# A change to a kernel

A Trainium2 kernel in raw Bass. Each change is traced through the code before it is run; then its result is given, and at the end why.

## The inputs

The reference program's inputs, by name, type and shape:

~~~text
x: float32 [100000, 64]
src: int32 [25000]
dst: int32 [25000]
edge_attr_3: float32 [25000, 3]
edge_weight: float32 [25000]
L0_gnn_w_proj: float32 [4, 64, 64]
L0_gnn_radial_score: float32 [4, 64]
L0_gnn_tangential_score: float32 [4, 64]
L0_gnn_radial_distance_scale: float32 []
L0_gnn_w_out: float32 [64, 64]
L1_gnn_nb_W: float32 [3, 64, 64]
L1_gnn_nb_b: float32 [3, 64]
L1_gnn_self_W: float32 [3, 64, 64]
L1_gnn_self_b: float32 [3, 64]
L1_gnn_att1_W: float32 [3, 128, 64]
L1_gnn_att1_b: float32 [3, 64]
L1_gnn_att2_W: float32 [3, 64, 1]
L1_gnn_att2_b: float32 [3, 1]
~~~

## The kernel

This version passes the check below. Parts that the changes do not touch are left out, as marked.

~~~python
from contextlib import ExitStack
import numpy as np
import concourse.bass as bass
from concourse import mybir
F32 = mybir.dt.float32
BF16 = mybir.dt.bfloat16
I32 = mybir.dt.int32
ALU = mybir.AluOpType
ACT = mybir.ActivationFunctionType
AX = mybir.AxisListType
ds = bass.ds
P = 128
N, F = 100000, 64
E = 25000
HEADS, LAYERS = 4, 3
H8 = 2 * HEADS
GAMMA, ZETA = -0.45, 1.05
LN_EPS = 1e-5
TE = 126
CARRY = TE
T = 200
HT = T // 2
SLOTS = T * TE
C = 4
NCH = T // C
RING = 5
DEEP = 24
ROWF = 2 * F + 1
GRP = 5
NG = T // GRP
EP_ = 125
PAIRS_IN = 2 * 16 * T // RING
ROWS_IN = PAIRS_IN + 16 * T // RING
SORT = 32768
SW = SORT // P
HALF = N // 2
OFFSET = 1 << 23
FLIP = -2147483648 + 32767
NOWHERE = 2.0e6
FAR = 1.0e6
T1 = 196
SL1 = T1 * P
RB1 = SL1 // 256
NC1 = T1 // C
USE_DST, USE_PUT, USE_POS = 0, 1, 2
LOW = -1.0e38
HUGE = 3.4028234663852886e38
HC = 8
KC = T // HC
SCAN = KC * TE
RW = 8
DCH = 96
DB = NCH
DA = DCH - DB
TAILP = (N - P * RW * DCH) // (2 * RW)
assert P * RW * DCH + 2 * RW * TAILP == N
def build(nc, a, out):
    ctx = ExitStack()
    with ctx:
        def sb(name, shape, dt=F32):
            return ctx.enter_context(nc.sbuf_tensor(name, shape, dt))
        def sem(name):
            return ctx.enter_context(nc.semaphore(name))
        def dram(name, shape, dt=F32):
            return nc.dram_tensor(name, shape, dt, kind="Internal").ap()
        def at(ap, offset, pattern):
            return bass.AP(tensor=ap.tensor, offset=offset, ap=pattern)
        key_d = dram("keys", (2, SORT))
        e_d = dram("edge_rows", (E, ROWF))
        dstf_d = dram("dst_float", (E, 1))
        NTROW = 128 + T * 128 + 128
        node_d = dram("tile_nodes", (2, NTROW))
        flag_d = dram("tile_flags", (2, 2, T))
# ... lines 74 to 84 left out
        S = regs[:, :].bitcast(BF16).rearrange("p (t e) -> p t e", e=P)
# ... lines 86 to 91 left out
        KA, KB = b1[:, 0:512], b1[:, 512:1024]
        NI = b1[:, 1024:1536].bitcast(I32)
        NF = b1[:, 1536:2048]
        EI = b1[:, 2048:2560].bitcast(I32)
        T1t, T2t = b1[:, 2560:3072], b1[:, 3072:3584]
        SG = b1[:, 4352:4368]
        PI = b1[:, 4368:4369].bitcast(I32)
        PB = b1[:, 4369:4376].bitcast(I32)
        TR = b1[0:HT, 4400:4400 + 512].bitcast(I32)
# ... lines 101 to 105 left out
        ND = ndf[:, 0:254].rearrange("r (q j) -> r q j", j=127)
# ... lines 107 to 109 left out
        NE = b1[0:HT, 9080:9080 + 252].rearrange("r (q j) -> r q j", j=126)
        NLt = b1[0:HT, 9600:9602]
        FUt = b1[0:HT, 9602:9604]
        NX = ndf[0:RB1, 254:512]
        NXr = b2[0:RB1, 2000:2258]
        EX, EXr = b2[0:RB1, 2300:2556], b2[0:RB1, 2600:2856]
        NP, EP = b2[0:RB1, 2900:3158], b2[0:RB1, 3200:3456]
        SC, SN = b2[0:RB1, 3500:3756], b2[0:RB1, 3800:4056]
        FULL = b2[0:RB1, 4060:4061]
        N48 = b2[0:RB1, 4061:4062]
        SMB = b2[0:RB1, 4100:4228].bitcast(BF16)
        PIX = [b2[0:RB1, 4300 + k * RB1:4300 + (k + 1) * RB1] for k in range(2)]
        PADT = b1[0:1, 9700:9828]
        INIT = b1[0:100, 10000:11000]
        node = [sb("node0", [P, T])]
        scat_i = [sb(f"scat_i{o}", [P, n_], I32) for o, n_ in enumerate((T, T1))]
        own_i = sb("own_i", [P, T1], I32)
        far_i = sb("far_i", [P, T1], I32)
# ... lines 128 to 131 left out
        G = sb("G", [P, 2, C, 2, F])
        XC = sb("XC", [P, 2, C, 2, F])
        SQ = sb("SQ", [P, 2, C, 2, F])
        VS = sb("VS", [P, 2, C, F])
        TS = sb("TS", [P, 2, C, F])
# ... lines 137 to 141 left out
        GR = regs[:, 0:DEEP * 8 * F].rearrange("p (r c d f) -> p r c d f", c=C, d=2, f=F)
        ROW = b2[:, 6000:6000 + 2 * C * ROWF].rearrange("p (b c f) -> p b c f", b=2, f=ROWF)
        DT = [regs[0:F + 1, k * GRP * P:(k + 1) * GRP * P] for k in range(2)]
        SE = sb("SE", [P, T, 2])
        Zs = [t_[:, :, :, :, :].rearrange("p b c d f -> p (b c d f)").rearrange("p (c h f) -> p c h f", c=C, f=F) for t_ in (G, XC)]
        ZTs = [SQ[:, :, :, :, :].rearrange("p b c d f -> p (b c d f)"), den[:, 1024:2048]]
        LGP = regs[:, 9480:9480 + T * H8]
        BT = den[:, 3200:4000].rearrange("p (t h) -> p t h", h=HEADS)
        NB = [den[:, k * 512:(k + 1) * 512].rearrange("p (t e) -> p t e", e=P) for k in range(2)]
        STg = [den[:, 2048 + k * 512:2560 + k * 512].rearrange("p (t e) -> p t e", e=P) for k in range(2)]
        IDS = den[0:64, 0:SCAN + 2]
        SQn = den[0:64, 0:SCAN]
        SAME = regs[0:64, 0:SCAN + 1]
        NEG = regs[0:64, 3160:3160 + SCAN + 1]
        SL = regs[0:64, 6320:6320 + SCAN]
        SP_ = regs[0:64, 9480:9480 + SCAN]
# ... lines 158 to 160 left out
        FLS = den[0:F, 4000:4400].rearrange("f (t k) -> f t k", k=2)
        AF, AB, BF_, BB = [den[0:F, k * 200:(k + 1) * 200] for k in range(4)]
        CF = den[0:F, 1024:1424].rearrange("f (k t) -> f k t", k=2)
        CT = den[0:HT, 1424:1680].rearrange("r (q f) -> r q f", f=F)
        FLB = [sb(f"FLB{o}", [F, 2, T]) for o in range(1)]
# ... lines 166 to 170 left out
        TAB = regs[:, 9500:9884].bitcast(BF16).rearrange("p (k j) -> p k j", k=3)
        four = lambda ap: ap.rearrange("p c d f -> p (c d) f")
        LR = [[regs[:, 6400 + b * 768 + n_ * 256:6656 + b * 768 + n_ * 256].rearrange("p (k f) -> p k f", f=F) for n_ in range(3)] for b in range(2)]
# ... lines 174 to 177 left out
        QI = [regs[:, 11880 + k * T1:11880 + (k + 1) * T1].bitcast(I32) for k in range(3)]
        far_r = regs[:, 12468:12468 + T1]
        ER = regs[0:RB1, 12670:12798].bitcast(BF16).rearrange("r (q j) -> r q j", q=2)
        FT = [den[:, b * 256:(b + 1) * 256] for b in range(2)]
        F12 = [den[:, 512 + b * 512:1024 + b * 512] for b in range(2)]
        HH = [den[:, 1536 + b * 256:1792 + b * 256] for b in range(2)]
        RB = [XC[:, b, 0:2].rearrange("p c d f -> p (c d f)").bitcast(BF16) for b in range(2)]
        OH = [SQ[:, b, 0:2].rearrange("p c d f -> p (c d f)").bitcast(BF16) for b in range(2)]
        PICK = [den[:, 1024 + k * 256:1280 + k * 256] for k in range(C)]
        Z = [den[:, 2048 + b * 256:2304 + b * 256].rearrange("p (k f) -> p k f", f=F) for b in range(2)]
        MR, PF, PB_, MT, DEGR = [den[0:RB1, 2560 + k * 256:2816 + k * 256] for k in range(5)]
        B1, B2, CARF, CARB = [den[0:1, 3840 + k * 100:3840 + k * 100 + RB1] for k in range(4)]
        X2 = den[0:1, 4240:4242]
        SUM = [G[:, b, 0:2].rearrange("p c d f -> p (c d) f") for b in range(2)]
# ... lines 192 to 198 left out
        farf = sb("farf", [P, T1])
        steps = sb("steps", [P, 256])
        row_of = sb("row_of", [P, 1])
        perm_i = [perm0, VAL1[:, :].bitcast(I32)]
        posv = VAL0[:, :]
        smr = sb("smr", [RB1, 257])
        SWAP = sb("SWAP", [P, P])
# ... lines 206 to 218 left out
        bank = [ctx.enter_context(nc.psum_tensor(f"bank{i}", [P, 512], F32)) for i in range(8)]
        s = {}
        def signal(name):
            if name not in s:
                s[name] = sem(name)
            return s[name]
# ... lines 225 to 239 left out
        def staged(n, stages):
            for i in range(n + max(lag for lag, _ in stages)):
                for lag, fn in stages:
                    if 0 <= i - lag < n:
                        fn(i - lag)
        def flat8(t_, b):
            return t_[:, b].rearrange("p c d f -> p (c d f)")
        def pair_major(t_):
            return t_[:, 0:T1].rearrange("p (c h q) -> p q h c", q=2, h=2)
        def by_pair(t_):
            return t_.rearrange("p (q h) f -> p q h f", h=2)
        def by_half(t_):
            return t_.rearrange("p (h q) f -> p q h f", h=2)
        def early(c):
            return isinstance(c, int) and c < 2
        def tiles(c, shift=0):
            return slice(c * C + shift, c * C + shift + C) if isinstance(c, int) else ds(c * C + shift, C)
        def one(c, k):
            return slice(c * C + k, c * C + k + 1) if isinstance(c, int) else ds(c * C + k, 1)
        def bc(ap, n):
            return ap.unsqueeze(len(ap.shape)).broadcast_to([*ap.shape, n])
        ctx.enter_context(nc.allow_non_contiguous_dma(reason="columns of flags, biases and ends of tiles"))
        block = ctx.enter_context(nc.Block())
        def dense_rows(ap, c):
            if isinstance(c, int):
                return ap[0:P * RW * DCH, :].rearrange("(p c r) f -> c p r f", c=DCH, r=RW)[c]
            return ap[0:P * RW * DCH, :].rearrange("(p c r) f -> c p r f", c=DCH, r=RW)[ds(c, 1)].rearrange("o p r f -> (o p) r f")
        def dense_tail(ap, u):
            return ap[P * RW * DCH:N, :].rearrange("(p u r) f -> u p r f", u=2, r=RW)[u]
        dBuf = list(zip(dX, dC, dQ))
        assert all(len(range(k, DA + 2, 3)) == (DA + 2) // 3 for k in range(3))
        RUN_A, RUN_B = ("da", 0, 0), ("da", DA + 2, (DA + 2) // 3)
        LOOP_A, LOOP_B = ("dl", 0, 0), ("dl", DB, DB // 2)
        def dense_stores(k):
            return len(range(k, DA + 2, 3))
        def dense_first(v, tag, c, k, n, j, buf):
            X_, C_, _ = buf[k]
            v.wait_ge(signal(f"{tag[0]}_in{k}"), (j + (tag[2] + 1)) * 16)
            v.tensor_reduce(dstat[0:n, k, 0], X_[0:n], AX.X, ALU.add)
            v.drain()
            v.scalar_tensor_tensor(C_[0:n], dstat[0:n, k, 0].unsqueeze(2).broadcast_to([n, RW, F]), -1.0 / F,
                                   X_[0:n], ALU.mult, ALU.add).then_inc(signal(f"{tag[0]}_cen"), 1)
        def dense_second(v, tag, c, k, n, buf):
            v.wait_ge(signal(f"{tag[0]}_sq"), c + (tag[1] + 1))
            v.tensor_reduce(dstat[0:n, k, 1], buf[k][2][0:n], AX.X, ALU.add).then_inc(signal(f"{tag[0]}_var"), 1)
        def dense_third(v, tag, c, k, n, buf):
            X_, C_, _ = buf[k]
            v.wait_ge(signal(f"{tag[0]}_std"), c + (tag[1] + 1))
            v.reciprocal(dstat[0:n, k, 2], dstat[0:n, k, 2])
            v.drain()
            v.scalar_tensor_tensor(C_[0:n], C_[0:n], 0.0,
                                   dstat[0:n, k, 2].unsqueeze(2).broadcast_to([n, RW, F]), ALU.max, ALU.mult)
            v.drain()
            v.tensor_tensor(X_[0:n], X_[0:n], C_[0:n], ALU.add).then_inc(signal(f"{tag[0]}_done"), 1)
        def dense_square(s_, tag, c, k, n, buf):
            s_.wait_ge(signal(f"{tag[0]}_cen"), c + (tag[1] + 1))
            s_.activation(buf[k][2][0:n], buf[k][1][0:n], ACT.Square).then_inc(signal(f"{tag[0]}_sq"), 1)
        def dense_root(s_, tag, c, k, n, buf):
            s_.wait_ge(signal(f"{tag[0]}_var"), c + (tag[1] + 1))
            s_.activation(dstat[0:n, k, 2], dstat[0:n, k, 1], ACT.Sqrt, bias=eps_c[0:n, :], scale=1.0 / F).then_inc(signal(f"{tag[0]}_std"), 1)
        def dense_sp(sp, tag, src, dst):
            t_ = tag
            def load(c, k, j):
                if j is not None:
                    sp.wait_ge(signal(f"{t_[0]}_out{k}"), (j + t_[2]) * 16)
                if isinstance(c, int) and c >= DA:
                    sp.dma_start(dX[k][0:TAILP], dense_tail(src, c - DA)).then_inc(signal(f"{t_[0]}_in{k}"), 16)
                else:
                    sp.dma_start(dX[k], dense_rows(src, c)).then_inc(signal(f"{t_[0]}_in{k}"), 16)
            def store(c, k):
                sp.wait_ge(signal(f"{t_[0]}_done"), c + (t_[1] + 1))
                if isinstance(c, int) and c >= DA:
                    sp.dma_start(dense_tail(dst, c - DA), dX[k][0:TAILP]).then_inc(signal(f"{t_[0]}_out{k}"), 16)
                else:
                    sp.dma_start(dense_rows(dst, c), dX[k]).then_inc(signal(f"{t_[0]}_out{k}"), 16)
            for c in range(3):
# ... lines 316 to 327 left out
        def dense_dve(v, tag):
            t_, parts = tag, lambda c: P if not isinstance(c, int) or c < DA else TAILP
            dense_first(v, t_, 0, 0, P, 0, dBuf)
            dense_first(v, t_, 1, 1, P, 0, dBuf)
# ... lines 332 to 345 left out
        def dense_act(s_, tag):
            t_, parts = tag, lambda c: P if not isinstance(c, int) or c < DA else TAILP
            dense_square(s_, t_, 0, 0, P, dBuf)
            turns = (DA - 1) // 3
            with s_.Fori(0, turns) as j:
                for k in range(3):
                    dense_square(s_, t_, j * 3 + k + 1, (k + 1) % 3, P, dBuf)
                    dense_root(s_, t_, j * 3 + k, k, P, dBuf)
            for c in range(3 * turns, DA + 2):
                if c + 1 < DA + 2:
                    dense_square(s_, t_, c + 1, (c + 1) % 3, parts(c + 1), dBuf)
                dense_root(s_, t_, c, c % 3, parts(c), dBuf)
        def pairs_sp(sp):
            for c in range(NCH + 1):
                if c < NCH:
                    b = c % 2
                    if c >= 2:
                        sp.wait_ge(signal(f"dl_out{b}"), 16 * (c // 2))
                    sp.dma_start(dBuf[b][0], dense_rows(a["x"], c + DA)).then_inc(signal(f"dl_in{b}"), 16)
                if c:
                    e, b = c - 1, (c - 1) % 2
                    sp.wait_ge(signal("g_row"), e + 1)
                    sp.dma_start(at(e_d, e * C * ROWF, [[T * ROWF, EP_], [1, C * ROWF]]),
                                 ROW[0:EP_, b].rearrange("p c f -> p (c f)")).then_inc(signal(f"e_out{b}"), 16)
                    sp.wait_ge(signal("dl_done"), e + 1)
                    sp.dma_start(dense_rows(x1_d, e + DA), dBuf[b][0]).then_inc(signal(f"dl_out{b}"), 16)
            for b in range(2):
                sp.wait_ge(signal(f"dl_out{b}"), 16 * (NCH // 2))
        def norm_dve(v, tag, c, b, dtag, buf, rows):
            flat = lambda t_: t_[:, b].rearrange("p c d f -> p (c d) f")
            v.tensor_reduce(stat[:, b, 0], rows, AX.X, ALU.add)
            v.drain()
            v.scalar_tensor_tensor(flat(XC), bc(stat[:, b, 0], F), -1.0 / F, rows, ALU.mult, ALU.add).then_inc(signal(f"{tag}_cen"), 1)
            if c:
                dense_third(v, dtag, c - 1, 1 - b, P, buf)
            v.wait_ge(signal(f"{tag}_sq"), c + 1)
            v.tensor_reduce(stat[:, b, 1], flat(SQ), AX.X, ALU.add).then_inc(signal(f"{tag}_var"), 1)
            dense_first(v, dtag, c, b, P, c // 2, buf)
            v.wait_ge(signal(f"{tag}_std"), c + 1)
            v.reciprocal(stat[:, b, 2], stat[:, b, 2])
            v.drain()
            v.scalar_tensor_tensor(flat(XC), flat(XC), 0.0, bc(stat[:, b, 2], F), ALU.max, ALU.mult)
            v.drain()
        def norm_act(s_, tag, c, b, dtag, buf):
            if c:
                dense_root(s_, dtag, c - 1, 1 - b, P, buf)
            s_.wait_ge(signal(f"{tag}_cen"), c + 1)
            s_.activation(SQ[:, b], XC[:, b], ACT.Square).then_inc(signal(f"{tag}_sq"), 1)
            s_.wait_ge(signal(f"{tag}_var"), c + 1)
            s_.activation(stat[:, b, 2], stat[:, b, 1], ACT.Sqrt, bias=eps_c[:, :], scale=1.0 / F).then_inc(signal(f"{tag}_std"), 1)
            dense_square(s_, dtag, c, b, P, buf)
        def pair_need(c):
            return (32 * C) * (c // RING + 1)
        def rows_need(q):
            return PAIRS_IN + (16 * GRP) * (q // RING + 1)
        def pairs(ap):
            return ap.rearrange("p c f -> p (c f)")
        def build_S_sp(sp, tag, o):
            def step(c, b, j):
                if not early(c):
                    sp.wait_ge(signal(f"{tag}_made{b}"), j)
                off = 128 + c * 512
                src = node_d[o:o + 1, off:off + 512] if isinstance(c, int) else node_d[o:o + 1, ds(off, 512)]
                sp.dma_start(NB[b].rearrange("p t e -> p (t e)"), src.broadcast_to([P, 512])).then_inc(signal(f"{tag}_ids{b}"), 16)
            pipelined(sp, [(0, step)])
        def build_S_dve(v, tag, o):
            def step(c, b, j):
                v.wait_ge(signal(f"{tag}_ids{b}"), (j + 1) * 16)
                v.tensor_tensor(S[:, tiles(c), :], NB[b], bc(node[o][:, tiles(c)], P), ALU.is_equal).then_inc(signal(f"{tag}_made{b}"), 1)
            pipelined(v, [(0, step)])
            v.drain()
            v.tensor_copy(SE[:, :, :], S[:, :, TE:])
            v.drain().then_inc(signal(f"{tag}_S"), 1)
        def carry_dve(v, tag, i=0):
            nl, fu = FLB[0][:, 0, :], FLB[0][:, 1, :]
            m = T - 1
            v.wait_ge(signal(f"{tag}_fl_c"), NCH * (i + 1))
            v.tensor_tensor(AF, nl, fu, ALU.mult)
            v.tensor_tensor(AB[:, 0:m], nl[:, 0:m], fu[:, 1:T], ALU.mult)
            v.tensor_tensor(BF_[:, 0:m], nl[:, 0:m], FLS[:, 0:m, 1], ALU.mult)
            v.tensor_tensor(BB[:, 0:m], nl[:, 0:m], FLS[:, 1:T, 0], ALU.mult)
            v.memset(CF[:, :, :], 0.0)
            v.drain()
            v.tensor_tensor_scan(CF[:, 0, 1:T], AF[:, 0:m], BF_[:, 0:m], 0.0, ALU.mult, ALU.add)
            v.tensor_tensor_scan(CF[:, 1, 0:m][:, ::-1], AB[:, 0:m][:, ::-1], BB[:, 0:m][:, ::-1], 0.0, ALU.mult, ALU.add)
            v.drain().then_inc(signal(f"{tag}_carry"), 1)
            v.wait_ge(signal(f"{tag}_carry_t"), i + 1)
            v.tensor_copy(CT.rearrange("r q f -> r (q f)"), bank[0][0:HT, 0:256]).then_inc(signal(f"{tag}_carry"), 1)
        def carry_pe(pe, tag, i=0):
            pe.wait_ge(signal(f"{tag}_carry"), 2 * i + 1)
            for q in range(4):
                ins = pe.transpose(bank[0][0:HT, q * F:(q + 1) * F], CF[:, q // 2, (q % 2) * HT:(q % 2 + 1) * HT], ident[0:F, 0:F])
            ins.then_inc(signal(f"{tag}_carry_t"), 1)
        def carry_sp(sp, tag, big, i=0):
            sp.wait_ge(signal(f"{tag}_carry"), 2 * i + 2)
            for q in range(4):
                sp.dma_start(big[CARRY + q // 2:CARRY + q // 2 + 1, (q % 2) * HT:(q % 2 + 1) * HT, :], CT[:, q, :]).then_inc(signal(f"{tag}_carried"), 16)
        def L0_sp(sp):
            for h in range(H8):
# ... lines 445 to 448 left out
                sp.dma_start(IDS[rows, SCAN + 1:SCAN + 2], at(node_d, 128 + KC * 128, [[KC * 128, HC], [1, 1]])).then_inc(signal("scan_ids"), 16)
            for n_ in range(2):
                sp.wait_ge(signal("ends_up"), n_ + 1)
                sp.dma_start(crow[0:1, 0:320], ccol[0:64, 0:5]).then_inc(signal("ends_row"), 16)
                sp.wait_ge(signal("carry_row"), n_ + 1)
                sp.dma_start(ccol[0:64, 5:7], carr[0:1, 0:128]).then_inc(signal("carry_col"), 16)
            sp.dma_start(FLB[0][:, :, :], at(flag_d, 0, [[0, F], [1, 2 * T]])).then_inc(signal("flags"), 16)
            sp.wait_ge(signal("alpha_out"), 4)
            build_S_sp(sp, "s0", 0)
            carry_sp(sp, "m", big1)
        def L0_pool(g, top):
            def step(c, b, j):
                g.wait_ge(signal("n_rows"), c + 1)
                g.sem_inc(signal("turn"), 1)
                for k in range(C):
                    g.indirect_dma_start(x1_d, bass.IndirectOffsetOnAxis(ap=idx_s[:, b, k:k + 1], axis=0), G[:, b, k, 0, :], None,
                                         bounds_check=top, oob_is_err=False).then_inc(signal(f"n_out{b}"), 16)
            pipelined(g, [(0, step)])
            for b in range(2):
                g.wait_ge(signal(f"n_out{b}"), 16 * C * (NCH // 2))
            g.sem_inc(signal("x1_fixed"), 1)
        def segment_ends(v, data, op0, op1, first, mask):
            v.tensor_tensor_scan(SP_, mask[:, 0:SCAN], data, first, op0, op1)
            v.tensor_tensor_scan(SQn[:, ::-1], mask[:, 1:SCAN + 1][:, ::-1], data[:, ::-1], first, op0, op1)
            v.drain()
            v.tensor_copy(ccol[0:64, 0:1], SP_[:, SCAN - 1:SCAN])
            v.tensor_copy(ccol[0:64, 1:2], SQn[:, 0:1]).then_inc(signal("ends_up"), 1)
        def row_carry(v, n_, is_max):
            R = crow[0:1, 0:320].rearrange("o (q k) -> o q k", k=5)
            last, frst, lp, ln_, full = [R[:, :, k] for k in range(5)]
            m = 63
            A_, B_ = carr[0:1, 128:192], carr[0:1, 192:256]
            A2_, B2_ = carr[0:1, 256:320], carr[0:1, 320:384]
            O = carr[0:1, 0:128].rearrange("o (q k) -> o q k", k=2)
            first = LOW if is_max else 0.0
            v.wait_ge(signal("ends_row"), 16 * (n_ + 1))
            v.memset(O, first)
            v.tensor_tensor(A_[:, 0:m], lp[:, 1:64], full[:, 0:m], ALU.mult)
            v.tensor_tensor(A2_[:, 0:m], ln_[:, 0:m], full[:, 1:64], ALU.mult)
            if is_max:
# ... lines 489 to 495 left out
                op0, op1 = ALU.add, ALU.max
            else:
                v.tensor_tensor(B_[:, 0:m], lp[:, 1:64], last[:, 0:m], ALU.mult)
                v.tensor_tensor(B2_[:, 0:m], ln_[:, 0:m], frst[:, 1:64], ALU.mult)
# ... lines 500 to 503 left out
            v.drain().then_inc(signal("carry_row"), 1)
            v.wait_ge(signal("carry_col"), 16 * (n_ + 1))
        def L0_dve(v):
            v.wait_ge(signal("e_in"), 16 * 3)
            for c in range(NCH):
                b = c % 2
                v.wait_ge(signal(f"ring{c % RING}"), pair_need(c))
                rows = GR[:, c % DEEP]
                norm_dve(v, "g", c, b, LOOP_A, dBuf, rows.rearrange("p c d f -> p (c d) f"))
# ... lines 513 to 555 left out
            for q in range(4):
                n_ = min(8, KC - 8 * q)
                v.wait_ge(signal("sm_back"), q + 1)
                B = bank[4 + q % 2][0:TE, 0:n_ * 64].rearrange("p (k r h c) -> p k r h c", r=2, h=HEADS, c=HC)
# ... lines 560 to 567 left out
            def weigh(c, b, j):
                if not early(c):
                    v.wait_ge(signal("m_tp"), c - 1)
                v.tensor_tensor(Zs[b], big1[:, tiles(c), :].unsqueeze(2).broadcast_to([P, C, HEADS, F]),
                                bc(BT[:, tiles(c), :], F), ALU.mult).then_inc(signal("m_z"), 1)
# ... lines 573 to 575 left out
            def guard(c, b, j):
                v.wait_ge(signal("n_sum"), c + 1)
                x_ = bank[b][:, 0:C * F]
                hi, lo = pairs(VS[:, b]), SQ[:, b].rearrange("p c d f -> p (c d f)")[:, 0:C * F]
                v.tensor_scalar(hi, x_, 0.0, HUGE, ALU.max, ALU.min)
                v.tensor_scalar(lo, x_, 0.0, -HUGE, ALU.min, ALU.max)
                v.drain()
                v.tensor_tensor(hi, hi, lo, ALU.add).then_inc(signal("n_safe"), 1)
            def renew(c, b, j):
                v.wait_ge(signal("n_proj"), c + 1)
                if not early(c):
                    v.wait_ge(signal(f"n_out{b}"), j * (16 * C))
                v.tensor_tensor(G[:, b, :, 0, :], bank[4 + b][:, 0:C * F].rearrange("p (c f) -> p c f", f=F), big2[:, tiles(c), :], ALU.add)
                v.tensor_copy(idx_s[:, b, :], scat_i[0][:, tiles(c)])
                v.drain().then_inc(signal("n_rows"), 1)
            pipelined(v, [(0, guard), (2, renew)])
        def L0_act(s_):
# ... lines 593 to 597 left out
            def rows_t(q):
                b = q % 2
                s_.wait_ge(signal("d_tp"), q + 1)
                if q >= 2:
                    s_.wait_ge(signal("d_lg"), q - 1)
                s_.activation(DT[b][:, 0:3 * P], bank[2 * b][0:F + 1, 0:3 * P], ACT.Copy)
                s_.activation(DT[b][:, 3 * P:5 * P], bank[2 * b + 1][0:F + 1, 0:2 * P], ACT.Copy).then_inc(signal("d_ev"), 1)
            def logits(q):
                s_.wait_ge(signal("d_lg"), q + 1)
                s_.activation(LGPk[:, q % GRP * GRP:(q % GRP + 1) * GRP, :, q // GRP],
                              bank[4 + q % 2][:, 0:GRP * H8].rearrange("p (k h) -> p k h", h=H8), ACT.Copy).then_inc(signal("lg_ready"), 1)
            LGPk = LGP.rearrange("p (k h c) -> p k h c", k=KC, h=H8)
            staged(NG, [(0, rows_t), (1, logits)])
            SLk = SL.rearrange("q (k e) -> q k e", e=TE)
            for q in range(7):
                n_ = min(4, KC - 4 * q)
                s_.wait_ge(signal("sm_t"), q + 1)
                s_.activation(SLk[:, 4 * q:4 * q + n_, :], bank[q % 2][0:64, 0:n_ * P].rearrange("q (k e) -> q k e", e=P)[:, :, 0:TE], ACT.Copy).then_inc(signal("sm_in"), 1)
            s_.wait_ge(signal("sm_sub"), 1)
            s_.activation(SL, SL, ACT.Exp).then_inc(signal("sm_exp"), 1)
            def out_t(c, b, j):
                s_.wait_ge(signal("m_tp"), c + 1)
                s_.activation(ZTs[b][:, 0:512], bank[2 * b][:, :], ACT.Copy)
                s_.activation(ZTs[b][:, 512:1024], bank[2 * b + 1][:, :], ACT.Copy).then_inc(signal("m_ev"), 1)
            def out_v(c, b, j):
                s_.wait_ge(signal("m_mm"), c + 1)
                s_.activation(pairs(VS[:, b]), bank[4 + b][:, 0:C * F], ACT.Copy, scale=1.0 / HEADS).then_inc(signal("m_v"), 1)
                s_.activation(big1[:, tiles(c), :], bank[4 + b][:, 0:C * F].rearrange("p (c f) -> p c f", f=F), ACT.Copy, scale=1.0 / HEADS)
            pipelined(s_, [(0, out_t), (1, out_v), (2, lambda c, b, j: ends_act(s_, "m", c, b, j))])
            def widen(c, b, j):
                if not early(c):
                    s_.wait_ge(signal("n_sum"), c - 1)
                    s_.sem_inc(signal("turn"), 1)
                s_.activation(STg[b], S[:, tiles(c), :], ACT.Copy).then_inc(signal("n_st"), 1)
            def out_g(c, b, j):
                s_.wait_ge(signal("n_tp"), c + 1)
                s_.activation(pairs(TS[:, b]), bank[2 + b][:, 0:C * F], ACT.Copy).then_inc(signal("n_gt"), 1)
            s_.wait_ge(signal("m_carry_t"), 1)
            pipelined(s_, [(0, widen), (1, out_g)])
        def ends_act(s_, tag, c, b, j, base=0):
            s_.wait_ge(signal(f"{tag}_fl"), c + (base + 1))
            s_.sem_inc(signal("turn"), 1)
            s_.activation(FLS[:, tiles(c), :], bank[6 + b][0:F, 0:2 * C].rearrange("f (c k) -> f c k", k=2), ACT.Copy).then_inc(signal(f"{tag}_fl_c"), 1)
        def ends_pe(pe, tag, ready, c, b, j, base=0, base2=0):
            pe.wait_ge(signal(ready), c + (base + 1))
            if not early(c):
                pe.wait_ge(signal(f"{tag}_fl_c"), c + (base2 - 1))
            pe.sem_inc(signal("turn"), 1)
            for k in range(C):
                ins = pe.matmul(bank[6 + b][0:F, 2 * k:2 * k + 2], VS[:, b, k, :], SE[:, one(c, k), :].rearrange("p o k -> p (o k)"), start=True, stop=True)
            ins.then_inc(signal(f"{tag}_fl"), 1)
        def L0_pe(pe):
            def turn(q):
                b = q % 2
                pe.wait_ge(signal(f"ring{q % RING}"), rows_need(q))
                if q >= 2:
                    pe.wait_ge(signal("d_ev"), q - 1)
                for k in range(GRP):
                    ins = pe.transpose(bank[2 * b + k // 3][0:F + 1, (k % 3) * P:(k % 3 + 1) * P], big[:, q * GRP + k, 0:F + 1], ident[:, :])
                ins.then_inc(signal("d_tp"), 1)
            def score(q):
                b = q % 2
                pe.wait_ge(signal("d_ev"), q + 1)
                if q >= 2:
                    pe.wait_ge(signal("lg_ready"), q - 1)
                for k in range(GRP):
                    ins = pe.matmul(bank[4 + b][:, k * H8:(k + 1) * H8], DT[b][:, k * P:(k + 1) * P], A2[0:F + 1, :], start=True, stop=True)
                ins.then_inc(signal("d_lg"), 1)
# ... lines 666 to 685 left out
            def turn_z(c, b, j):
                pe.wait_ge(signal("m_z"), c + 1)
                for q in range(2):
                    for k in range(C):
                        ins = pe.transpose(bank[2 * b + q][:, k * P:(k + 1) * P], Zs[b][:, k, 2 * q:2 * q + 2, :].rearrange("p h f -> p (h f)"), ident[:, :])
                ins.then_inc(signal("m_tp"), 1)
            def project(c, b, j):
                pe.wait_ge(signal("m_ev"), c + 1)
                for k in range(C):
                    for q in range(2):
                        ins = pe.matmul(bank[4 + b][:, k * F:(k + 1) * F], ZTs[b][:, q * 512 + k * P:q * 512 + (k + 1) * P], wm[:, q, :],
                                        start=(q == 0), stop=(q == 1))
                ins.then_inc(signal("m_mm"), 1)
# ... lines 699 to 701 left out
            def total(c, b, j):
                pe.wait_ge(signal("n_st"), c + 1)
                for k in range(C):
                    ins = pe.matmul(bank[b][:, k * F:(k + 1) * F], STg[b][:, k, :], big1[:, one(c, k), :].rearrange("p o f -> p (o f)"), start=True, stop=True)
                ins.then_inc(signal("n_sum"), 1)
            def turn_g(c, b, j):
                pe.wait_ge(signal("n_safe"), c + 1)
                for q in range(C // 2):
                    ins = pe.transpose(bank[2 + b][:, q * P:(q + 1) * P], pairs(VS[:, b, 2 * q:2 * q + 2, :]), ident[:, :])
                ins.then_inc(signal("n_tp"), 1)
            def out_proj(c, b, j):
                pe.wait_ge(signal("n_gt"), c + 1)
                if not early(c):
                    pe.wait_ge(signal("n_rows"), c - 1)
                for q in range(C // 2):
                    ins = pe.matmul(bank[4 + b][:, q * P:(q + 1) * P], pairs(TS[:, b, 2 * q:2 * q + 2, :]), wo[:, :], start=True, stop=True)
                ins.then_inc(signal("n_proj"), 1)
            pe.wait_ge(signal("m_carried"), 16 * 4)
            pipelined(pe, [(0, total), (1, turn_g), (2, out_proj)])
        def order1_tiles_sp(sp):
            sp.wait_ge(signal("decoded1"), 1)
            sp.dma_start(at(same_d, 0, [[256, RB1], [1, 256]]), SMB).then_inc(signal("flags1"), 16)
            sp.dma_start(cross_d, smr[48:49, 256:257]).then_inc(signal("flags1"), 16)
        def ring_need(use, i):
            k = i % RING
            return ROWS_IN + (16 * C) * (use * len(range(k, NC1, RING)) + i // RING + 1)
        def ahead(g, use, order, issue):
            for i, c in enumerate(order):
                landed = signal(f"ring{i % RING}")
                if i >= RING:
                    g.wait_ge(landed, ring_need(use, i - RING))
                for u in range(C * c, C * c + C):
                    issue(u).then_inc(landed, 16)
        def ahead_done(eng, use):
            for k in range(RING):
                eng.wait_ge(signal(f"ring{k}"), ROWS_IN + (16 * C) * ((use + 1) * len(range(k, NC1, RING))))
        FORWARD, REVERSED = list(range(NC1)), list(range(NC1))[::-1]
        def order_of(l):
            return REVERSED if l else FORWARD
        def half_need(b, l, i):
            return 16 * (l * len(range(b, NC1, 2)) + i // 2 + 1)
        def L1_pool(g, top):
            ahead(g, USE_POS, FORWARD, lambda u: g.indirect_dma_start(
                DCc[:, u:u + 1], None, pos_d, bass.IndirectOffsetOnAxis(ap=far_i[:, u:u + 1], axis=0), bounds_check=top, oob_is_err=False))
            ahead_done(g, USE_POS)
            g.sem_inc(signal("pos_in"), 1)
            for c in range(NC1):
# ... lines 749 to 751 left out
                for k in range(C):
                    for d, ix in enumerate((own_i, far_i)):
                        grp, u = d * C + k, tile_of(c, k)
                        g.indirect_dma_start(G[:, b, grp // 2, grp % 2, :], None, x1_d, bass.IndirectOffsetOnAxis(ap=ix[:, u:u + 1], axis=0),
                                             bounds_check=top, oob_is_err=False).then_inc(signal(f"h_in{b}"), 16)
            g.wait_ge(signal("pos_split"), 1)
            for c in range(NC1):
# ... lines 759 to 765 left out
            for c in range(NC1):
                b = c % 2
                g.wait_ge(signal("q2_fin"), c + 1)
                for k in range(C):
                    u = tile_of(c, k)
                    g.indirect_dma_start(out, bass.IndirectOffsetOnAxis(ap=scat_i[1][:, u:u + 1], axis=0), SUM[b][:, k, :], None,
                                         bounds_check=top, oob_is_err=False).then_inc(signal(f"f_out{b}"), 16)
            for b in range(2):
                g.wait_ge(signal(f"f_out{b}"), 16 * C * len(range(b, NC1, 2)))
        def sums_of(ap, c):
            return ap[C * P * c:C * P * (c + 1), :].rearrange("(k e) f -> e k f", e=P)
        def tile_of(c, grp):
            return C * c + 2 * (grp % 2) + grp // 2
        def L1_sp(sp):
# ... lines 780 to 810 left out
            for l in range(LAYERS):
                def spread(c, l=l):
                    b = c % 2
                    if l or c >= 2:
                        sp.wait_ge(signal("o_hot"), l * NC1 + c - 1)
                    sp.dma_start(RB[b], row_d[:, C * P * c:C * P * (c + 1)].broadcast_to([P, C * P])).then_inc(signal(f"o_ids{b}"), 16)
                def store(c, l=l):
                    sp.wait_ge(signal("q_out"), l * NC1 + c + 1)
                    sp.dma_start(sums_of(xt_d[l], c), TS[:, c % 2]).then_inc(signal(f"q_stored{c % 2}"), 16)
                def load(c):
                    b = c % 3
                    if c >= 3:
                        sp.wait_ge(signal("q2_fin"), c - 2)
                    sp.dma_start(LR[b][0].rearrange("p k f -> p (k f)"), base_d[c]).then_inc(signal(f"q2_ld{b}"), 16)
                    for n_ in range(2):
                        sp.dma_start(LR[b][1 + n_], sums_of(xt_d[n_], c)).then_inc(signal(f"q2_ld{b}"), 16)
                if l < 2:
                    staged(NC1, [(0, spread), (5, store)])
                    for b in range(2):
                        sp.wait_ge(signal(f"q_stored{b}"), 16 * len(range(b, NC1, 2)) * (l + 1))
                    sp.sem_inc(signal("table"), 1)
                else:
                    for b in range(2):
                        sp.wait_ge(signal(f"h_stored{b}"), 16 * len(range(b, NC1, 2)))
                    staged(NC1, [(0, spread), (2, load)])
        def L1_dve(v):
# ... lines 837 to 883 left out
            for l in range(LAYERS):
                rowsum_dve(v, l)
                aggregate_dve(v, l)
                if l < 2:
                    v.wait_ge(signal("s_bt"), NC1 * (l + 1))
                    for c in REVERSED:
                        lo, hi = 2 * P * c, 2 * P * (c + 1)
                        v.drain()
                        v.tensor_tensor_scan(ownT[:, lo:hi][:, ::-1], sameB[:, lo + 1:hi + 1][:, ::-1], ownT[:, lo:hi][:, ::-1],
                                             ownT[:, hi:hi + 1] if c < NC1 - 1 else 0.0, ALU.mult, ALU.max).then_inc(signal("h_own"), 1)
        def rowsum_dve(v, l):
            v.wait_ge(signal("r_sig"), l + 1)
# ... lines 896 to 899 left out
            def both(i0, i1):
                v.tensor_tensor_scan(PF, smr[:, 0:256], MT, i0, ALU.mult, ALU.add)
                v.tensor_tensor_scan(PB_[:, ::-1], smr[:, 1:257][:, ::-1], MT[:, ::-1], i1, ALU.mult, ALU.add)
                return v.drain()
# ... lines 904 to 948 left out
        def aggregate_dve(v, l):
            def hot(c):
                v.wait_ge(signal(f"o_ids{c % 2}"), half_need(c % 2, l, c))
                if c >= 2:
                    v.wait_ge(signal("o_mm"), l * NC1 + c - 1)
                v.tensor_scalar(OH[c % 2], RB[c % 2], row_of[:, 0:1], None, ALU.is_equal).then_inc(signal("o_hot"), 1)
# ... lines 955 to 967 left out
            def scan(c):
                lo, hi = 2 * P * c, 2 * P * (c + 1)
                if c:
                    v.wait_ge(signal("s_scan"), l * NC1 + c)
                v.wait_ge(signal("z_t"), l * NC1 + c + 1)
                v.tensor_tensor_scan(ownT[:, lo:hi], sameB[:, lo:hi], bank[c % 2][:, 0:256], ownT[:, lo - 1:lo] if c else 0.0, ALU.mult, ALU.add).then_inc(signal("s_scan"), 1)
                if c == NC1 - 1:
                    v.drain().then_inc(signal("s_last"), 1)
                    v.wait_ge(signal("s_swap"), l + 1)
                    v.scalar_tensor_tensor(ownT[:, hi - 1:hi], bank[6][:, 480:481], crossB[:, 0:1], ownT[:, hi - 1:hi], ALU.mult, ALU.add)
                    v.drain().then_inc(signal("s_last"), 1)
            def final(c):
                b, d = c % 2, c % 3
                v.wait_ge(signal(f"q2_ld{d}"), 48 * (c // 3 + 1))
                v.tensor_tensor(LR[d][1], LR[d][1], LR[d][2], ALU.add)
                v.wait_ge(signal("s_bt"), l * NC1 + c + 1)
                if c >= 2:
                    v.wait_ge(signal(f"f_out{b}"), 16 * C * (c // 2))
                v.tensor_tensor(SUM[b], bank[6 + b][:, 0:256].rearrange("p (k f) -> p k f", f=F), LR[d][0], ALU.add)
                v.drain()
                v.tensor_tensor(by_pair(SUM[b]), by_pair(SUM[b]), by_half(LR[d][1]), ALU.add).then_inc(signal("q2_fin"), 1)
# ... lines 989 to 993 left out
                def fill(i, l=l, order=order):
                    c, b = order[i], i % 2
                    if l == 0:
                        norm_act(s_, "h", c, b, LOOP_B, bBuf)
                        s_.wait_ge(signal("h_xc"), c + 1)
                        s_.activation(far[:, C * c:C * c + C, :].rearrange("p k f -> p (k f)"), flat8(XC, b)[:, 256:512], ACT.Copy).then_inc(signal("h_cc"), 1)
                    s_.wait_ge(signal("h_t"), l * NC1 + i + 1)
                    if l == 0:
                        s_.activation(ownT[:, 256 * c:256 * c + 256], bank[b][:, 0:256], ACT.Copy)
                    s_.activation(FT[b], bank[b][:, 256:512], ACT.Copy).then_inc(signal("h_e1"), 1)
                def e2(i, l=l):
                    b = i % 2
                    s_.wait_ge(signal("h_m1"), l * NC1 + i + 1)
                    s_.activation(F12[b][:, 0:256], bank[2 + b][:, 0:256], ACT.Relu, bias=bias1[:, 0, l:l + 1])
                    s_.activation(F12[b][:, 256:512], bank[2 + b][:, 256:512], ACT.Relu, bias=bias1[:, 1, l:l + 1]).then_inc(signal("h_e2"), 1)
                def e3(i, l=l):
                    b = i % 2
                    s_.wait_ge(signal("h_m2"), l * NC1 + i + 1)
                    if l or i >= 2:
                        s_.wait_ge(signal("h_m3"), l * NC1 + i - 1)
                    s_.activation(HH[b], bank[4 + b][:, 0:256], ACT.Relu, bias=bias2[:, l:l + 1]).then_inc(signal("h_e3"), 1)
# ... lines 1015 to 1024 left out
                def rows(c, l=l):
                    b = c % 2
                    s_.wait_ge(signal("s_bt"), l * NC1 + c + 1)
                    if l or c >= 2:
                        s_.wait_ge(signal(f"q_stored{b}"), half_need(b, l, c) - 16)
                    s_.activation(by_half(TS[:, b]), by_pair(bank[6 + b][:, 0:256].rearrange("p (k f) -> p k f", f=F)), ACT.Copy).then_inc(signal("q_out"), 1)
                if l < 2:
                    staged(NC1, [(0, rows)])
        def L1_pe(pe):
# ... lines 1034 to 1038 left out
            for l in range(LAYERS):
                order = order_of(l)
                def turn(i, l=l, order=order):
# ... lines 1042 to 1048 left out
                    else:
                        pe.wait_ge(signal(f"ring{i % RING}"), ring_need(USE_POS + l, i))
                        for q in range(2):
                            ins = pe.transpose(bank[b][:, (2 + q) * P:(3 + q) * P], far[:, C * c + 2 * q:C * c + 2 * q + 2, :].rearrange("p h f -> p (h f)"), ident[:, :])
                    ins.then_inc(signal("h_t"), 1)
                def m1(i, l=l, order=order):
                    c, b = order[i], i % 2
                    pe.wait_ge(signal("h_e1"), l * NC1 + i + 1)
                    if l:
                        pe.wait_ge(signal("h_own"), (l - 1) * NC1 + i + 1)
                    if l or i >= 2:
                        pe.wait_ge(signal("h_e2"), l * NC1 + i - 1)
                    pe.matmul(bank[2 + b][:, 0:256], wb[:, 0, l, :], ownT[:, 256 * c:256 * c + 256], start=True, stop=True)
                    pe.matmul(bank[2 + b][:, 256:512], wb[:, 1, l, :], FT[b], start=True, stop=True).then_inc(signal("h_m1"), 1)
                def m2(i, l=l):
                    b = i % 2
                    pe.wait_ge(signal("h_e2"), l * NC1 + i + 1)
                    if l or i >= 2:
                        pe.wait_ge(signal("h_e3"), l * NC1 + i - 1)
                    pe.matmul(bank[4 + b][:, 0:256], at1[:, 0, l, :], F12[b][:, 0:256], start=True, stop=False)
                    pe.matmul(bank[4 + b][:, 0:256], at1[:, 1, l, :], F12[b][:, 256:512], start=False, stop=True).then_inc(signal("h_m2"), 1)
                def m3(i, l=l, order=order):
                    c = order[i]
                    pe.wait_ge(signal("h_e3"), l * NC1 + i + 1)
                    pe.matmul(bank[6][0:RB1, 0:256], at2[:, l, 48 - c:48 - c + RB1], HH[i % 2], start=(i == 0), stop=(i == NC1 - 1)).then_inc(signal("h_m3"), 1)
# ... lines 1074 to 1086 left out
                def bring(c, l=l):
                    b = c % 2
                    pe.wait_ge(signal("o_hot"), l * NC1 + c + 1)
                    if c >= 2:
                        pe.wait_ge(signal("o_val"), l * NC1 + c - 1)
                    for k in range(C):
                        for part in range(3):
                            ins = pe.matmul(bank[2 + 2 * b + k // 2][:, (k % 2) * 256:(k % 2) * 256 + 256], OH[b][0:RB1 + 1, k * P:(k + 1) * P],
                                            TAB[0:RB1 + 1, part, :], start=(part == 0), stop=(part == 2))
                    ins.then_inc(signal("o_mm"), 1)
                def turn_z(c, l=l):
                    b = c % 2
                    pe.wait_ge(signal("z_done"), l * NC1 + c + 1)
                    if c >= 2:
                        pe.wait_ge(signal("s_scan"), l * NC1 + c - 1)
                    for q in range(2):
                        ins = pe.transpose(bank[b][:, q * P:(q + 1) * P], Z[b][:, 2 * q:2 * q + 2, :].rearrange("p h f -> p (h f)"), ident[:, :])
                    ins.then_inc(signal("z_t"), 1)
# ... lines 1105 to 1120 left out
        def _(sp):
# ... lines 1122 to 1143 left out
            sp.wait_ge(signal("floats_made"), 1)
            sp.dma_start(dstf_d[0:full * SW, :].rearrange("(p j) w -> p (j w)", j=SW), NF[0:full, 0:SW]).then_inc(signal("tables_out"), 16)
            sp.dma_start(dstf_d[full * SW:E, :].rearrange("(p j) w -> p (j w)", p=1), NF[full:full + 1, 0:part]).then_inc(signal("tables_out"), 16)
            sp.dma_start(pos_d.rearrange("(p j) w -> p (j w)", p=100), INIT).then_inc(signal("tables_out"), 16)
            sp.wait_ge(signal("sorted"), 1)
# ... lines 1149 to 1168 left out
        def _(v):
# ... lines 1170 to 1209 left out
            def exchange(cur, oth, d):
                x = cur.rearrange("p (g t d) -> p g t d", t=2, d=d)
                y = oth.rearrange("p (g t d) -> p g t d", t=2, d=d)
                v.drain()
                v.tensor_tensor(y[:, :, 0, :], x[:, :, 0, :], x[:, :, 1, :], ALU.min)
                v.tensor_tensor(y[:, :, 1, :], x[:, :, 0, :], x[:, :, 1, :], ALU.max)
                return oth, cur
# ... lines 1217 to 1304 left out
            v.wait_ge(signal("tiles_turned"), 2)
            halves = lambda b_: b_[:, 0:T1].rearrange("p (q h c) -> p q h c", q=2, h=2)
            v.tensor_scalar(pair_major(own_i), halves(bank[5]), float(N - 1), None, ALU.min)
            v.tensor_copy(pair_major(scat_i[1]), halves(bank[3]))
            v.tensor_copy(pair_major(perm_i[1]), halves(bank[4]))
            flags = [bank[5][0:1, 200 + k * RB1:200 + (k + 1) * RB1] for k in range(3)]
            v.tensor_copy(link[:, :], flags[0])
# ... lines 1312 to 1333 left out
        def _(s_):
            s_.wait_ge(signal("scores_t"), 1)
            s_.activation(wT, bank[6][0:F, :], ACT.Copy).then_inc(signal("scores_c"), 1)
            s_.wait_ge(signal("scores_t"), 2)
            s_.activation(A2[0:F, :], bank[7][0:F, 0:H8], ACT.Copy).then_inc(signal("scores_c"), 1)
            L0_act(s_)
            L1_act(s_)
        @block.tensor
        def _(pe):
# ... lines 1343 to 1363 left out
            for o_, t_, r_ in ((bank[3][0:RB1, 0:258], NX, NXr), (bank[4][0:RB1, 0:256], EX, EXr)):
                pe.matmul(o_, PIX[0], t_, start=True, stop=False)
                ins = pe.matmul(o_, PIX[1], r_, start=False, stop=True)
            ins.then_inc(signal("laid1"), 1)
            pe.wait_ge(signal("decoded"), 1)
            for n_, t_ in enumerate((NTt, SIt, Et)):
                for h in range(2):
                    ins = pe.transpose(bank[n_][:, h * HT:(h + 1) * HT], t_[:, h, :], ident[0:HT, 0:HT])
            ins.then_inc(signal("tiles_turned"), 1)
            pe.wait_ge(signal("decoded1"), 1)
            for n_, t_ in enumerate((SC, EP, NP[:, 1:257])):
                for q in range(2):
                    pe.transpose(bank[3 + n_][:, q * RB1:(q + 1) * RB1], t_[:, q * P:(q + 1) * P], ident[0:RB1, 0:RB1])
            for n_, t_ in enumerate((smr[:, 0:1], FULL, smr[:, 256:257])):
                ins = pe.matmul(bank[5][0:1, 200 + n_ * RB1:200 + (n_ + 1) * RB1], t_, ident[0:RB1, 0:RB1], start=True, stop=True)
            ins.then_inc(signal("tiles_turned"), 1)
            L0_pe(pe)
            L1_pe(pe)
        @block.gpsimd
        def _(g):
            top = g.to_reg(N - 1)
            for o in range(2):
                g.iota(EI[:, o * SW:(o + 1) * SW], [[1, SW]], base=0, channel_multiplier=SW)
            g.iota(PI, [[0, 1]], base=0, channel_multiplier=1)
            g.iota(posn, [[P, T1]], base=0, channel_multiplier=1)
            g.iota(stepn, [[1, 256]], base=0, channel_multiplier=0)
            g.memset(ident[:, :], 0.0)
            g.memset(SWAP[:, :], 0.0)
            for k in range(2):
                g.memset(PIX[k], 0.0)
            g.drain()
            g.tensor_copy(posv, posn)
            g.tensor_copy(steps[:, :], stepn)
            g.affine_select(ident[:, :], ident[:, :], [[-1, P]], ALU.not_equal, 1.0, base=0, channel_multiplier=1)
            g.affine_select(SWAP[:, 0:F], SWAP[:, 0:F], [[-1, F]], ALU.not_equal, 1.0, base=-F, channel_multiplier=1)
            g.affine_select(SWAP[:, F:P], SWAP[:, F:P], [[-1, F]], ALU.not_equal, 1.0, base=0, channel_multiplier=1)
            g.affine_select(PIX[0][:, 0:49], PIX[0][:, 0:49], [[-1, 49]], ALU.not_equal, 1.0, base=0, channel_multiplier=1)
            g.affine_select(PIX[1], PIX[1], [[1, RB1]], ALU.not_equal, 1.0, base=-146, channel_multiplier=1)
            g.drain().then_inc(signal("iotas"), 1)
            g.wait_ge(signal("e_in"), 16 * 3)
            for c in range(NCH):
                landed = signal(f"ring{c % RING}")
                if c >= RING:
                    g.wait_ge(landed, pair_need(c - RING))
                if c >= DEEP:
                    g.wait_ge(signal("g_row"), c - DEEP + 1)
                for k in range(C):
                    for d in range(2):
                        g.indirect_dma_start(GR[:, c % DEEP, k, d, :], None, a["x"],
                                             bass.IndirectOffsetOnAxis(ap=by_e[d][:, c * C + k:c * C + k + 1], axis=0),
                                             bounds_check=top, oob_is_err=False).then_inc(landed, 16)
            g.wait_ge(signal("indices_ready"), 1)
            g.wait_ge(signal("tables_out"), 16 * 3)
            g.wait_ge(signal("nodes_out"), 16 * 5)
            g.wait_ge(signal("flags1"), 32)
            for b in range(2):
                g.wait_ge(signal(f"e_out{b}"), 16 * (NCH // 2))
            for q in range(NG):
                landed = signal(f"ring{q % RING}")
                if q >= RING:
                    g.wait_ge(landed, rows_need(q - RING))
                for t in range(q * GRP, (q + 1) * GRP):
                    g.indirect_dma_start(big[:, t, :], None, e_d, bass.IndirectOffsetOnAxis(ap=perm0[:, t:t + 1], axis=0),
                                         bounds_check=top, oob_is_err=False).then_inc(landed, 16)
            for k in range(RING):
                g.wait_ge(signal(f"ring{k}"), ROWS_IN)
            ahead(g, USE_DST, FORWARD, lambda u: g.indirect_dma_start(
                farf[:, u:u + 1], None, dstf_d, bass.IndirectOffsetOnAxis(ap=perm_i[1][:, u:u + 1], axis=0), bounds_check=top, oob_is_err=False))
            ahead(g, USE_PUT, FORWARD, lambda u: g.indirect_dma_start(
                pos_d, bass.IndirectOffsetOnAxis(ap=scat_i[1][:, u:u + 1], axis=0), posv[:, u:u + 1], None, bounds_check=top, oob_is_err=False))
            ahead_done(g, USE_PUT)
            g.tensor_copy(far_i[:, :], farf[:, :])
            g.drain()
            L0_pool(g, top)
            L1_pool(g, top)
mid_side, end_side = [], []
_INS = ["x", "src", "dst", "edge_weight", "L0_gnn_w_proj", "L0_gnn_radial_score", "L0_gnn_tangential_score",
        "L0_gnn_radial_distance_scale", "L0_gnn_w_out", "L1_gnn_nb_W", "L1_gnn_nb_b", "L1_gnn_self_W",
        "L1_gnn_self_b", "L1_gnn_att1_W", "L1_gnn_att1_b", "L1_gnn_att2_W", "L1_gnn_att2_b"]
def kernel(**inputs):
    import concourse.bacc as bacc
    from concourse.bass_utils import run_bass_kernel_spmd
    nc = bacc.Bacc("TRN2", target_bir_lowering=False, num_devices=1)
    arrays, a = {}, {}
    for name in _INS:
        value = np.ascontiguousarray(inputs[name])
        if value.ndim == 0:
            value = value.reshape(1)
        arrays["in_" + name] = value
        a[name] = nc.dram_tensor("in_" + name, value.shape, mybir.dt.from_np(value.dtype), kind="ExternalInput").ap()
    out = nc.dram_tensor("out_0", (N, F), F32, kind="ExternalOutput").ap()
    del mid_side[:], end_side[:]
    build(nc, a, out)
    r = run_bass_kernel_spmd(nc, [arrays], core_ids=[0])
    return r.results[0]["out_0"]
~~~

## The check

Each version is built for the chip and then run in the instruction-level simulator with its race detector on. The run must end, and the outputs must be finite and agree with the reference within bounds. A version can fail by a data race, a semaphore race, a deadlock, NaN or inf, wrong values, a read of memory that it has not written, or a refusal by the build. The simulator fills memory that was never written with NaN and refuses most reads of bytes that still belong to an earlier tile.

## Change 1, to the kernel above

~~~diff
--- before.py
+++ after.py
@@ -31,6 +31,7 @@
 EP_ = 125
 PAIRS_IN = 2 * 16 * T // RING
 ROWS_IN = PAIRS_IN + 16 * T // RING
+FIRST = 10
 SORT = 32768
 SW = SORT // P
 HALF = N // 2
@@ -396,8 +397,10 @@
             dense_square(s_, dtag, c, b, P, buf)
         def pair_need(c):
             return (32 * C) * (c // RING + 1)
+        def first_in(k, n_=FIRST):
+            return PAIRS_IN + (16 * C) * len(range(k, n_, RING))
         def rows_need(q):
-            return PAIRS_IN + (16 * GRP) * (q // RING + 1)
+            return first_in(q % RING) + (16 * GRP) * (q // RING + 1)
         def pairs(ap):
             return ap.rearrange("p c f -> p (c f)")
         def build_S_sp(sp, tag, o):
@@ -1414,6 +1417,19 @@
                                              bounds_check=top, oob_is_err=False).then_inc(landed, 16)
             g.wait_ge(signal("indices_ready"), 1)
             g.wait_ge(signal("tables_out"), 16 * 3)
+            def fetch_dst(c0, c1):
+                for c in range(c0, c1):
+                    landed = signal(f"ring{c % RING}")
+                    if c - c0 >= RING:
+                        g.wait_ge(landed, first_in(c % RING, c - RING + 1) if c0 == 0 else ring_need(USE_DST, c - RING))
+                    for u in range(C * c, C * c + C):
+                        g.indirect_dma_start(farf[:, u:u + 1], None, dstf_d, bass.IndirectOffsetOnAxis(ap=perm_i[1][:, u:u + 1], axis=0),
+                                             bounds_check=top, oob_is_err=False).then_inc(landed, 16)
+            for k in range(RING):
+                g.wait_ge(signal(f"ring{k}"), PAIRS_IN)
+            fetch_dst(0, FIRST)
+            for k in range(RING):
+                g.wait_ge(signal(f"ring{k}"), first_in(k))
             g.wait_ge(signal("nodes_out"), 16 * 5)
             g.wait_ge(signal("flags1"), 32)
             for b in range(2):
@@ -1427,8 +1443,7 @@
                                          bounds_check=top, oob_is_err=False).then_inc(landed, 16)
             for k in range(RING):
                 g.wait_ge(signal(f"ring{k}"), ROWS_IN)
-            ahead(g, USE_DST, FORWARD, lambda u: g.indirect_dma_start(
-                farf[:, u:u + 1], None, dstf_d, bass.IndirectOffsetOnAxis(ap=perm_i[1][:, u:u + 1], axis=0), bounds_check=top, oob_is_err=False))
+            fetch_dst(FIRST, NC1)
             ahead(g, USE_PUT, FORWARD, lambda u: g.indirect_dma_start(
                 pos_d, bass.IndirectOffsetOnAxis(ap=scat_i[1][:, u:u + 1], axis=0), posv[:, u:u + 1], None, bounds_check=top, oob_is_err=False))
             ahead_done(g, USE_PUT)
~~~

### Trace

1. The hunks in diff order.
 - Constants: `FIRST = 10` is new. `ROWS_IN` keeps its text.
 - Helpers: `first_in(k, n_)` is new, and `rows_need(q)` now starts from `first_in(q % RING)` instead of `PAIRS_IN`. This touches the thresholds on `ring0` to `ring4` that Pool and PE use.
 - Pool, after `tables_out`: `fetch_dst` is defined, five waits at `PAIRS_IN` are added, then `fetch_dst(0, FIRST)`, then five waits at `first_in(k)`. It touches `farf[:, 0:40]`, `perm_i[1]`, `dstf_d` and the ring semaphores.
 - Pool, after the row gathers: `ahead(g, USE_DST, ...)` becomes `fetch_dst(FIRST, NC1)`, which writes `farf[:, 40:196]`.

2. Base counts. `PAIRS_IN = 2*16*200//5 = 1280`. The pair gathers issue 8 DMAs of 16 per chunk, and 10 chunks per ring, so 128*10 = 1280, which agrees. `ROWS_IN = 1280 + 640 = 1920`. The row gathers put 5 DMAs of 16 (80) on a ring for each q, with 8 values of q per ring, giving 640. In the kernel before the change, `rows_need(35)` is 1280 + 80*8 = 1920 = `ROWS_IN`, so the five waits at `ROWS_IN` drained the last rows.

3. The early block. Does it keep its own counts? Pool first waits for 1280 on every ring. c = 0..4 issue 4 DMAs each, 64 per ring. At c = 5 the wait is `first_in(0, 1)` = 1280 + 64*1 = 1344, exactly the value after c = 0. At c = 9, k = 4 and n_ = 5, so `len(range(4, 5, 5))` = 1 and the wait is again 1344. After c = 9 each ring totals 1280 + 128 = 1408, and `first_in(k)` with n_ = 10 gives two chunks for every k, 1408. The early block is drained fully before any row gather is issued.

4. DVE reads the pair ring late: `v.wait_ge(signal(f"ring{c % RING}"), pair_need(c))`, at most 128*10 = 1280. Could a new dst increment stand in for a pair increment there? Pool issues the first dst DMA only after each ring has reached 1280, and only pair DMAs contribute up to that value. So every pair has landed before any new increment, and this wait cannot be met by the wrong ones.

5. Inputs of the early gathers. `dstf_d` is written by two DMAs counted in `tables_out`, and `g.wait_ge(signal("tables_out"), 16 * 3)` precedes the block. `perm_i[1]` is VAL1, written by `v.tensor_copy(pair_major(perm_i[1]), halves(bank[4]))`. The increment of `indices_ready` is among the lines left out, so whether it follows that copy cannot be read; Pool does wait on it before the block. `farf` is its own tensor `sb("farf", [P, T1])`, and its printed Pool reader is the `tensor_copy` after `ahead_done`. The operand forms are the ones the removed call used, so they are legal for this indirect DMA on Pool.

6. Row gathers, first trips. q = 0..4 take no wait inside the loop, but 1408 has been waited for. PE waits in `turn(q)` at `rows_need(0)` = 1408 + 80 = 1488. At q = 5, Pool waits for `rows_need(0)` = 1488 and then issues 80 more. Middle: q = 20 waits for `rows_need(15)` = 1408 + 320 = 1728, the true value after q = 15. Last on ring0: q = 35 waits for `rows_need(30)` = 1408 + 560 = 1968, then issues five DMAs that raise the ring to 2048. PE needs `rows_need(35)` = 1408 + 640 = 2048.

7. The drain after the loop. `for k in range(RING): g.wait_ge(signal(f"ring{k}"), ROWS_IN)` is unchanged at 1920. The final row value is now 2048, and each ring was already known to be at 1968 before its last q was issued. So do these five waits wait for anything? They do not: 1920 < 1968 on every ring. The rows of q = 35..39 can all be in flight when Pool moves on.

8. What comes next on Pool is `fetch_dst(FIRST, NC1)`. c = 10 has `c - c0` = 0, so no wait is taken for c = 10..14. c = 10 issues 4 DMAs of 16 on `ring0` at once, behind the five row DMAs of q = 35. Increments of both kinds are then outstanding on ring0 from a base of 1968: 80 from rows and 64 from dst. PE's wait for 2048 needs 80 increments; 64 from dst plus 16 from rows meet it.

9. Does Pool queue order save it? Both sets are issued through GpSimd. The Trainium skill, in "DMA: Bandwidth & Descriptors", says that DMAs run over up to 16 engines which finish independently, and that two DMAs in flight on one semaphore can make a wait pass before the earlier one has landed, because the later one's early engine completions fill the count. That is this case. The same text asks for one semaphore per slot in flight. Nothing printed on the Pool queue lies between the q = 35 issue and the c = 10 issue except the vacuous waits.

10. Consequence on PE: `pe.transpose(..., big[:, q * GRP + k, 0:F + 1], ...)` for q = 35 may read `big[:, 175:180]` before those row DMAs have landed. The same holds for q = 36..39 with c = 11..14 on ring1 to ring4. Part of `L0_pe` is left out, but the wait on the ring and the read are printed in its `turn`. If PE has already passed its wait on a given schedule, the values come out right; the order is still not enforced.

11. Later counts. c = 15 waits for `ring_need(USE_DST, 10)` = 1920 + 64*3 = 2112. True value: 1408 + 640 + 64 = 2112. This one demands all row and dst increments issued on ring0 so far, so it is sound. At the end of dst, ring0 is 1920 + 640 = 2560 and ring4 is 1920 + 576 = 2496, matching what the USE_PUT thresholds assume. The flaw is confined to the drain between rows and dst.

12. Deadlock check. Every threshold is reachable: 1280, 1344, 1408, up to 2048, then 2112. The early block needs `indices_ready` and `tables_out`, which Pool already waited for in that place. The pair stores and `g_row` do not wait for Pool's dst gathers in the printed lines. No cycle shows.

13. Weighing. The early part and the shifted thresholds are exact; the stale `ROWS_IN` drain (1920 where 2048 is needed) lets dst increments mix with the last row increments under PE's waits at 2048. The forecast is a semaphore race on ring0 to ring4, met at the tail of the row gathers. An unordered access to `big` is the consequence behind it, and wrong values depend on timing, so both rank lower.

Verdict before the run: it fails with a semaphore race (chance of passing: 6 in 100).

### Result

The version failed with a semaphore race.

~~~text
SemaphoreRace: PE (I-12129) waits for semaphore $172 ring0 >= 2048, which can be met by Pool (I-18934) (incremented it to 1984), Pool (I-18935) (incremented it to 2000), Pool (I-18936) (incremented it to 2016), Pool (I-18937) (incremented it to 2032), Pool (I-18938) (incremented it to 2048) and also by Pool (I-18934) (incremented it to 1984), Pool (I-18935) (incremented it to 2000), Pool (I-18936) (incremented it to 2016), Pool (I-18937) (incremented it to 2032), Pool (I-18938) (incremented it to 2048), Pool (I-18968) (incremented it to 2064), Pool (I-18969) (incremented it to 2080), Pool (I-18970) (incremented it to 2096), Pool (I-18971) (incremented it to 2112), Pool (I-18989) (incremented it to 2128), Pool (I-18990) (incremented it to 2144), Pool (I-18991) (incremented it to 2160), Pool (I-18992) (incremented it to 2176), Pool (I-19014) (incremented it to 2192), Pool (I-19015) (increm
~~~

## Trying a fix

Steps 7 and 8 found it. PE's `ring0` wait at 2048 is that of q = 35; Pool's increments to 1984–2048 are its rows, those from 2064 on dst gathers, before the message is cut. The stale `ROWS_IN` drain, 1920, must demand 2048.

~~~diff
--- before.py
+++ after.py
@@ -1443,5 +1443,5 @@
                                          bounds_check=top, oob_is_err=False).then_inc(landed, 16)
             for k in range(RING):
-                g.wait_ge(signal(f"ring{k}"), ROWS_IN)
+                g.wait_ge(signal(f"ring{k}"), rows_need(NG - RING + k))
             fetch_dst(FIRST, NC1)
             ahead(g, USE_PUT, FORWARD, lambda u: g.indirect_dma_start(
~~~

`rows_need(NG - RING + k)` is 1408 + 640 = 2048 on every ring, so each later dst increment follows all the increments that PE counts. The value is reachable from DMAs already issued, and `ring_need` still fits: 2112 at c = 15. The remaining risk is hidden in left-out lines: a DVE write of `farf` or `perm_i[1]` after `indices_ready` that is not ordered behind the early gathers would race with them. That seems unlikely, so a pass is expected. Chance of passing: 88 in 100.

The patched version passed the check.

The pass confirms that a drain at 2048 on each ring removes the race; the patched version was not run on a chip. The patch cures the fault and leaves the early `fetch_dst(0, FIRST)` in place. It gives up the overlap of the last row gathers with the first dst gathers after them, an overlap that the kernel before the change did not have either. The doubt about `farf` and `perm_i[1]` did not show in this run.

## Why change 1 failed

The rule, that a wait must not be reachable by different increments, comes from the message. The Trainium skill's "DMA: Bandwidth & Descriptors" says that a later DMA's engine completions can fill a shared count. Before the change, `ROWS_IN` was the full total of pair and row increments, so the drain itself protected PE's last waits. A chip could let PE transpose rows of `big` not yet landed (not run).

The trace in hindsight. The forecast was right, and steps 7 and 8 decided it; their arithmetic holds. One sentence of step 9 is false: between the issue of q = 35 and that of c = 10, Pool also waits on ring1 to ring4 for, and issues, the row gathers of q = 36..39. They do not touch ring0, so the conclusion stands. Step 5 left the increment of `indices_ready` open because its lines are left out; the patched version keeps that early block unchanged and passes, which settles that doubt for the check.

To carry over. When DMAs are added early to a semaphore shared by several phases, recompute every absolute drain that follows as well as the per-step thresholds. Compare each drain with the highest value already waited for before it, because a stale constant may wait for nothing.
